# A change to a kernel

A Trainium2 kernel in Tile for eight cores. Each change is traced through the code before it is run; then its result is given, and at the end why.

## The kernel

This version passes the check below.

~~~python
import numpy as np
import ml_dtypes
import concourse.bass as bass
import concourse.tile as tile
from concourse import mybir
from concourse.replica_groups import PhysicalAddress, get_dma_mask_from_physical, logical_to_physical_core_id
BF = mybir.dt.bfloat16
F32 = mybir.dt.float32
AF = mybir.ActivationFunctionType
OP = mybir.AluOpType
GROUPS = [list(range(8))]
EPS = 1e-5
def input_shard_spec():
    c8 = ("core_a", "core_b", "hbm")
    return {
        "L0_attn_hidden_states": (c8, None, None),
        "L0_ffn_W1": (None, c8, None),
        "L0_ffn_W2": (None, None, c8),
    }
def _consts():
    p = np.arange(128)
    ident = np.eye(128, dtype=np.float32)
    mask = (p[:, None] <= p[None, :]).astype(np.float32)
    neg = np.where(p[:, None] < p[None, :], -1e30, 0.0).astype(np.float32)
    sel = np.zeros((128, 8), np.float32)
    for i in range(128):
        if i % 32 < 24:
            sel[i, i % 8] = -1.0
    return np.concatenate([ident, mask, sel, neg, np.tile(np.eye(32, dtype=np.float32), (4, 1))], axis=1).astype(ml_dtypes.bfloat16)
LAT = 0.12
def _patterns():
    hi = (np.arange(512) % 128 >= 64).astype(np.float32)
    c = np.ones((128, 512), np.float32)
    c[27::32] = -1e30 * hi
    lo = np.broadcast_to((np.arange(256) % 128 < 64).astype(np.float32), (64, 256))
    return c.astype(ml_dtypes.bfloat16), np.ascontiguousarray(lo).astype(ml_dtypes.bfloat16)
class Job:
    __slots__ = ("eng", "cost", "fn", "deps", "alloc", "free", "prio", "aset", "batch", "lat", "end", "start", "n")
    def __init__(self, eng, cost, fn, deps, alloc, free, prio, aset, batch, lat):
        self.eng, self.cost, self.fn, self.deps = eng, cost, fn, [d for d in deps if d is not None]
        self.alloc, self.free, self.prio, self.aset, self.batch, self.lat = alloc, free, prio, aset, batch, lat
        self.end = self.start = None
class Plan:
    def __init__(self, slots):
        self.jobs = []
        self.slots = {k: [0.0] * n for k, n in slots.items()}
        self.left = {}
    def job(self, eng, cost, fn, deps=(), alloc=(), free=(), prio=50, aset=None, batch=None, lat=LAT):
        j = Job(eng, cost, fn, deps, alloc, free, prio, aset, batch, lat)
        j.n = len(self.jobs)
        self.jobs.append(j)
        if batch is not None:
            self.left[batch] = self.left.get(batch, 0) + 1
        return j
    def run(self):
        t_eng = {}
        cur_set, lock, mode = None, None, None
        todo, outs, wait, rdy = [], {}, {}, {}
        for j in self.jobs:
            ds = set(j.deps)
            wait[j] = len(ds)
            for d in ds:
                outs.setdefault(d, []).append(j)
            if not ds:
                todo.append(j)
                rdy[j] = 0.0
        order = []
        while todo:
            best = {}
            for j in todo:
                est = max(t_eng.get(j.eng, 0.0), rdy[j])
                ok = True
                for p in j.alloc:
                    if not self.slots[p]:
                        ok = False
                        break
                    est = max(est, min(self.slots[p]))
                if not ok:
                    continue
                key = est
                if j.eng == "P" and j.aset != mode:
                    key = est + 0.1
                if j.eng == "A":
                    if lock is not None and j.batch != lock and j.aset is not None:
                        continue
                    if j.aset is not None and j.aset != cur_set and j.batch is None:
                        key = est + 1.5
                b = best.get(j.eng)
                now = t_eng.get(j.eng, 0.0)
                k = (max(key, now + 0.15), j.prio, j.n)
                if b is None or k < b[0]:
                    best[j.eng] = (k, est, j)
            assert best, [(j.n, j.eng) for j in todo][:20]
            k, est, j = min(best.values(), key=lambda v: (v[1], v[0]))
            cost = j.cost
            if j.eng == "A" and j.aset is not None and j.aset != cur_set:
                cost += 1.29
                cur_set = j.aset
            if j.eng == "P" and j.aset != mode:
                cost += 0.11
                mode = j.aset
            if j.batch is not None:
                self.left[j.batch] -= 1
                lock = j.batch if self.left[j.batch] else None
            for p in j.alloc:
                self.slots[p].remove(min(self.slots[p]))
            j.start = est
            j.end = est + cost
            t_eng[j.eng] = j.end
            for p in j.free:
                self.slots[p].append(j.end + j.lat)
            todo.remove(j)
            order.append(j)
            for o in outs.get(j, ()):
                wait[o] -= 1
                if not wait[o]:
                    rdy[o] = max([0.0] + [d.end + (d.lat if d.eng != o.eng else 0.02) for d in o.deps])
                    todo.append(o)
        self.finish = max(j.end for j in order)
        for j in order:
            if j.fn is not None:
                j.fn()
        return order
def bc(ap, shape):
    return ap.to_broadcast(shape)
def kernel(tc: tile.TileContext, ins: dict, outs: list) -> None:
    nc = tc.nc
    V, S, G, T = nc.vector, nc.scalar, nc.gpsimd, nc.tensor
    x_in = ins["L0_attn_hidden_states"]
    Wi = ins["L0_attn_W_in"]
    out = outs[0]
    csg_d, ilo_d = (nc.inline_tensor(a, name=n) for a, n in zip(_patterns(), ("csg_d", "ilo_d")))
    cst_d = nc.inline_tensor(_consts(), name="cst_d")
    from contextlib import ExitStack
    es = ExitStack()
    with es:
        P = es.enter_context(tc.tile_pool(name="persist", bufs=1))
        WP = es.enter_context(tc.tile_pool(name="wp", bufs=4))
        R2 = es.enter_context(tc.tile_pool(name="rot", bufs=2))
        H1 = es.enter_context(tc.tile_pool(name="hp", bufs=1))
        DG = es.enter_context(tc.tile_pool(name="dgp", bufs=4))
        U4P = es.enter_context(tc.tile_pool(name="u4p", bufs=2))
        WQ = es.enter_context(tc.tile_pool(name="wqp", bufs=1))
        R3 = es.enter_context(tc.tile_pool(name="rot3", bufs=3))
        DR = es.enter_context(tc.tile_pool(name="dr", bufs=1, space=bass.MemoryType.DRAM))
        BIG = es.enter_context(tc.tile_pool(name="big", bufs=2, space=bass.MemoryType.PSUM))
        MED = es.enter_context(tc.tile_pool(name="med", bufs=2, space=bass.MemoryType.PSUM))
        FF = es.enter_context(tc.tile_pool(name="ff", bufs=2, space=bass.MemoryType.PSUM))
        SSDP = lambda n: 60 + 2 * n
        U4G = (3, 4, 6, 5, 7)
        plan = Plan({"U4": 1, "WQ": 1, "d4": 1, "WP": 4, "BIG": 2, "MED": 2, "FF": 2, "u": 3, "E": 2, "g1": 3, "dg": 4, "M0": 2, "M1": 2, "h": 1, "d2": 2, "M2": 2})
        J = plan.job
        pe = lambda cols: cols * 0.52e-3
        def pt(shape, dt, name):
            return P.tile(shape, dt, name=name)
        x0 = pt([128, 2, 256], BF, "x0")
        cst = pt([128, 424], BF, "cst")
        ident = cst[:, 0:128]
        mask = cst[:, 128:256]
        sel = cst[:, 256:264]
        neg = cst[:, 264:392]
        st1 = pt([124, 128], BF, "st1")
        st2 = pt([34, 512], BF, "st2")
        st4 = pt([128, 128], BF, "st4")
        st5 = pt([8, 128], BF, "st5")
        w4 = pt([128, 136], BF, "w4")
        I4 = cst[:, 392:424]
        st3 = pt([10, 128], BF, "st3")
        Ah = pt([64, 1], BF, "Ah")
        dtb = pt([64, 1], BF, "dtb")
        Dbc = pt([128, 64], BF, "Dbc")
        b2 = pt([6, 256], BF, "b2")
        wst = U4P.tile([128, 4, 1040], BF, tag="U4", name="U4")[:].rearrange("p g x -> p (g x)")
        w1s = wst[:, 0:1536].rearrange("p (i d) -> p i d", i=6)
        w2s = wst[:, 1536:3072].rearrange("p (i a h) -> p i a h", i=6, a=2)
        w16 = pt([128, 2, 320], BF, "w16")
        wo = pt([128, 32, 256], BF, "wo")
        ones = pt([128, 1], BF, "ones")
        zt = pt([128, 512], BF, "zt")
        neghalf = pt([128, 1], F32, "neghalf")
        identf = pt([64, 64], F32, "identf")
        xn = pt([128, 2, 256], BF, "xn")
        xnT = pt([128, 2, 256], BF, "xnT")
        pc = pt([128, 134], F32, "pc")
        cw = pt([128, 34, 4], BF, "cw")
        Dc = pt([128, 32], F32, "Dc")
        mine = {}
        wff = [pt([128, 8, 2, 4, 128], BF, f"wff{i}") for i in range(3)]
        dtT = pt([64, 384], F32, "dtT")
        edec = pt([64, 128], BF, "edec")
        n127 = pt([64, 1], F32, "n127")
        Af = pt([64, 1], F32, "Af")
        csg = pt([128, 2, 256], BF, "csg")
        mov = pt([128, 2, 8, 256], BF, "mov")
        dtt = pt([128, 3, 64], F32, "dtt")
        xT = pt([128, 34, 256], BF, "xT")
        dtx = pt([128, 2, 4096], BF, "dtx")
        cbm = pt([128, 3, 128], BF, "cbm")
        sz = pt([128, 32, 256], BF, "sz")
        fin0 = pt([128, 2, 256], F32, "fin0")
        fin = [xn[:, a, :] for a in range(2)]
        csd = DR.tile([8, 4, 8, 256], BF, name="csd")
        decd = DR.tile([64, 128], BF, name="decd")
        yg = sz
        sq = xT
        b1c = pc[:, 0:48]
        cbc = pc[:, 48:82]
        nwc = pc[:, 82:114]
        gc = pc[:, 114:124]
        lbc = pc[:, 124:134]
        SP = nc.sync
        DL = 1.6
        gate = [None]
        def dma(**kw):
            ins_ = SP.dma_start(**kw)
            if gate[0] is not None:
                tc.add_manual_dep(ins_.ins, gate[0].name, mybir.DependencyInfo(
                    mybir.DependencyClass.Sync, mybir.DependencyReason.DATA), reason="send first")
                gate[0] = None
        def load(kb, fn, deps=(), alloc=(), prio=50, eng="SP", n=1):
            return J(eng, max(kb / 330.0, 0.2 * n), fn, deps, alloc, (), prio, lat=DL)
        j_x = load(128, lambda: dma(out=x0[:], in_=x_in[0].rearrange("(a p) d -> p a d", p=128)), prio=0)
        j_cst = load(100, lambda: dma(out=cst[:], in_=cst_d[:, :]), prio=1)
        small = []
        def ld_small():
            q = nc.scalar
            q.dma_start(st2[:], ins["L0_attn_conv_w"][:, :].rearrange("(r p) k -> r (p k)", p=128))
            q.dma_start(st1[48:82, :], ins["L0_attn_conv_b"][:].rearrange("(r p) -> r p", p=128))
            q.dma_start(st1[0:48, :], ins["L0_ffn_B1"][:, :].rearrange("i (r p) -> (i r) p", p=128))
            q.dma_start(st1[82:114, :], ins["L0_attn_norm_w"][:].rearrange("(r p) -> r p", p=128))
            q.dma_start(st1[114:124, :], ins["L0_ffn_LN_G"][:, :].rearrange("i (r p) -> (i r) p", p=128))
            q.dma_start(st3[:], ins["L0_ffn_LN_B"][:, :].rearrange("i (r p) -> (i r) p", p=128))
            q.dma_start(dtb[:], ins["L0_attn_dt_bias"][:].rearrange("(p o) -> p o", o=1))
            q.dma_start(Ah[:], ins["L0_attn_A"][:].rearrange("(p o) -> p o", o=1))
        j_sm = J("A", 0.8, ld_small, prio=0, lat=6.2)
        def ld_w12(j):
            dma(out=w2s[:, 2 * j:2 * j + 2].rearrange("p i a h -> p (i a) h"),
                in_=ins["L0_ffn_W2"][2 * j:2 * j + 2].rearrange("i (a p) h -> p (i a) h", p=128))
            dma(out=w1s[:, 2 * j:2 * j + 2], in_=ins["L0_ffn_W1"][2 * j:2 * j + 2].rearrange("i h d -> h i d"))
        Wv = Wi[:, :].rearrange("(a p) c -> p a c", p=128)
        wc = {}
        def ld_w(c):
            if c == 16:
                t = w16
                n = 320
            else:
                t = WP.tile([128, 2, 512], BF, tag="w", name="w")
                n = 512
            dma(out=t[:], in_=Wv[:, :, c * 512:c * 512 + n])
            wc[c] = t
        j_w = {}
        j_w12 = {}
        chunks = []
        ORD = [0, 2, 1, 3, 4, 6, 5, 7]
        for g in ORD:
            chunks += [8 + g, g]
        def ldw(c, prio):
            j_w[c] = load(264 if c < 16 else 165, lambda: ld_w(c), alloc=["WP"] if c < 16 else [], prio=prio)
        ldw(16, 3)
        j_w12[0] = load(264, lambda: ld_w12(0), prio=2, n=2)
        for k in range(4):
            ldw(chunks[k], 4 + k)
        j_b2 = load(6, lambda: dma(out=b2[:], in_=ins["L0_ffn_B2"][:, :]), prio=9)
        def ld_w4():
            cv = ins["L0_attn_conv_w"][:, :].rearrange("(G c) k -> G (c k)", c=32)
            dma(out=st4[:], in_=cv[0:128])
            dma(out=st5[:], in_=cv[128:136])
        j_st4 = load(40, ld_w4, prio=10, n=2)
        j_w12[1] = load(264, lambda: ld_w12(1), prio=9, n=2)
        for k in range(4, 8):
            ldw(chunks[k], 6 + k)
        j_w12[2] = load(264, lambda: ld_w12(2), prio=15, n=2)
        for k in range(8, 16):
            ldw(chunks[k], 12 + k)
        j_D = load(32, lambda: dma(out=Dbc[:], in_=ins["L0_attn_D"][:].partition_broadcast(128)), prio=17)
        j_wo = []
        for k in range(4):
            def f(k=k):
                dma(out=wo[:, 8 * k:8 * k + 8, :], in_=
                             ins["L0_attn_W_out"][1024 * k:1024 * (k + 1), :].rearrange("(r p) d -> p r d", p=128))
            j_wo.append(load(524, f, prio=40 + k))
        def consts():
            V.memset(ones[:], 1.0)
            V.memset(neghalf[:], -0.5)
            V.memset(zt[:], 0.0)
        j_c0 = J("V", 0.4, consts, prio=0)
        def f_warm():
            wt = BIG.tile([128, 2, 512], F32, tag="big", name="warm")
            for k in range(10):
                T.matmul(wt[:, k % 2, :], zt[:, 0:128], zt[:], start=True, stop=True)
        J("P", 4.3, f_warm, [j_c0], ["BIG"], ["BIG"], prio=0)
        def f_csg():
            dma(out=csg[:], in_=csg_d[:, :].rearrange("p (r t) -> p r t", r=2))
            dma(out=csd[:, 3, :, :], in_=ilo_d[:, :].rearrange("(g e) t -> g e t", g=8))
        j_csg = J("SP", 0.6, f_csg, prio=16)
        j_c1 = J("V", 0.1, lambda: V.tensor_copy(identf[:], cst[0:64, 0:64]), [j_cst], prio=5)
        def ve_of(var_ap, tag, scale):
            ve = R3.tile([128, 1], F32, tag="ve" + tag, name="ve")
            V.tensor_scalar(ve[:], var_ap, scale, EPS, OP.mult, OP.add)
            return ve
        def pow_of(ve, tag):
            rs = R3.tile([128, 1], F32, tag="rs" + tag, name="rs")
            G.tensor_tensor(rs[:], ve[:], neghalf[:], OP.pow)
            return rs
        def layernorm_jobs(src, dst, deps, prio, free=(), src_fn=None):
            box = {}
            def f1():
                s = src()
                st = R3.tile([128, 6], F32, tag="bst", name="bst")
                V.bn_stats(st[:], s)
                ag = R3.tile([128, 2], F32, tag="bag", name="bag")
                V.bn_aggr(ag[:], st[:])
                box["ag"] = ag
                box["ve"] = ve_of(ag[:, 1:2], "l", 1.0)
            def f2():
                box["rs"] = pow_of(box["ve"], "l")
            def f3():
                V.tensor_scalar(dst(), src(), box["ag"][:, 0:1], box["rs"][:], OP.subtract, OP.mult)
            a = J("V", 0.73, f1, deps, prio=prio)
            b = J("G", 0.51, f2, [a], prio=prio)
            return J("V", 0.45, f3, [b], free=free, prio=prio)
        j_xnT = []
        for a in range(2):
            ln = layernorm_jobs(lambda a=a: x0[:, a, :], lambda a=a: xn[:, a, :], [j_x, j_c0], 1)
            box = {}
            def ft(a=a, box=box):
                tp = FF.tile([128, 2, 128], BF, tag="ff", name="tp")
                for d in range(2):
                    T.transpose(tp[:, d, :], xn[:, a, 128 * d:128 * d + 128], ident)
                box["tp"] = tp
            jt = J("P", 0.2, ft, [ln, j_cst], ["FF"], prio=1)
            j_xnT.append(J("V", 0.25, lambda a=a, box=box: V.tensor_copy(xnT[:, :, 128 * a:128 * a + 128], box["tp"][:]),
                           [jt], free=["FF"], prio=1))
        def vecs():
            vp = MED.tile([128, 512], BF, tag="med", name="vp")
            T.transpose(vp[:, 0:124], st1[:, :], ident[0:124, 0:124])
            T.transpose(vp[:, 124:134], st3[:, :], ident[0:10, 0:10])
            st2v = st2[:].rearrange("r (p k) -> r k p", k=4)
            for k in range(4):
                T.transpose(vp[:, 134 + 34 * k:168 + 34 * k], st2v[:, k, :], ident[0:34, 0:34])
            B["vp"] = vp
        B = {}
        j_vp = J("P", 0.4, vecs, [j_sm, j_cst], ["MED"], prio=2)
        def vecs2():
            vp = B["vp"]
            V.tensor_copy(cw[:].rearrange("p r k -> p k r"), vp[:, 134:270].rearrange("p (k r) -> p k r", k=4))
            V.tensor_copy(pc[:], vp[:, 0:134])
        j_pc = J("V", 0.45, vecs2, [j_vp], free=["MED"], prio=2)
        def dcs():
            Dv = Dbc[:].rearrange("p (c two) -> p two c", two=2)
            V.tensor_copy(Dc[0:64, :], Dv[0:64, 0, :])
            V.tensor_copy(Dc[64:128, :], Dv[64:128, 1, :])
        j_dc = J("V", 0.3, dcs, [j_sm, j_D], prio=60)
        cc = es.enter_context(tc.collective(replica_groups=GROUPS, shared_outs=[w[:] for w in wff], sems=3)) if False else None
        j_ff = []
        bcs = {}
        for j in range(3):
            last = None
            cps = []
            for l in range(2):
                box = {}
                def f1(j=j, l=l, box=box):
                    i = 2 * j + l
                    wp = MED.tile([128, 4, 128], BF, tag="med", name="wp")
                    for d in range(2):
                        T.transpose(wp[:, d, :], w1s[:, i, 128 * d:128 * d + 128], ident)
                        T.transpose(wp[:, 2 + d, :], w2s[:, i, d, :], ident)
                    box["wp"] = wp
                def f2(j=j, l=l, box=box):
                    if l == 0:
                        mine[j] = R2.tile([128, 2, 4, 128], BF, tag="mine", name="mine")
                    V.tensor_copy(mine[j][:, l], box["wp"][:])
                jt = J("P", 0.28, f1, [j_w12[j], j_cst] + cps[-1:], ["MED"], ["U4"] if (j, l) == (2, 1) else (), prio=3)
                cps.append(J("V", 0.35, f2, [jt] + cps[-1:], free=["MED"], prio=3))
            def ft(j=j):
                if j == 0:
                    B["cc_cm"] = tc.collective(replica_groups=GROUPS, shared_outs=[w[:] for w in wff], sems=3)
                    B["cc"] = B["cc_cm"].__enter__()
                c = B["cc"]
                inc = c.remote_dma_broadcast_einops(
                    wff[j][:].rearrange("p r l k h -> p r (l k h)"),
                    mine[j][:].rearrange("p l k h -> p (l k h)"),
                    remote_sem=c.sems[j], repeat="R p f -> S p R f")
                gate[0] = c.last_trigger.ins if hasattr(c.last_trigger, "ins") else c.last_trigger
                c.wait_inc(c.sems[j], inc, acquire=[wff[j][:]])
                if j == 2:
                    B["cc_cm"].__exit__(None, None, None)
            cuts = (3, 8, 12)
            jt = J("G", 0.2, ft, cps + [j_w[chunks[cuts[j] - 1]]], prio=0)
            j_ff.append(J("SP", 6.2, None, [jt], prio=0, lat=1.2))
            for c in chunks[cuts[j]:]:
                j_w[c].deps.append(j_ff[j])
            if j < 2:
                j_w12[j + 1].deps.append(j_ff[j])
            if j == 0:
                for jj in [j_b2, j_D, j_st4] + j_wo:
                    jj.deps.append(j_ff[0])
        def f_dt():
            dps = MED.tile([64, 256], F32, tag="med", name="dps")
            for a in range(2):
                T.matmul(dps[:], w16[:, a, 256:320], xnT[:, a, :], start=a == 0, stop=a == 1)
            B["dps"] = dps
        j_dt = J("P", pe(512), f_dt, j_xnT + [j_w[16]], ["MED"], prio=4)
        j_sp = J("A", 0.36, lambda: S.activation(dtT[:, 0:256], B["dps"][:], AF.Softplus, bias=dtb[:]), [j_dt, j_sm],
                 free=["MED"], prio=1, aset="P")
        def f_cs():
            dA = R3.tile([64, 256], F32, tag="g1", name="dA")
            V.tensor_copy(Af[:], Ah[:])
            V.tensor_scalar(dA[:], dtT[:, 0:256], Af[:], None, OP.mult)
            cs = R3.tile([64, 256], F32, tag="g1", name="cs")
            B["cs"] = cs
            spl = R2.tile([64, 3, 256], BF, tag="E", name="spl")
            B["spl"] = spl
            V.tensor_tensor_scan(cs[:], bc(ones[0:64, 0:1], [64, 256]), dA[:], 0.0, OP.mult, OP.add)
            r1 = R3.tile([64, 256], F32, tag="g1", name="r1")
            r2 = R3.tile([64, 256], F32, tag="g1", name="r2")
            V.tensor_scalar(n127[:], cs[:, 127:128], -1.0, None, OP.mult)
            V.tensor_copy(spl[:, 0, :], cs[:])
            V.tensor_tensor(r1[:], cs[:], spl[:, 0, :], OP.subtract)
            V.tensor_copy(spl[:, 1, :], r1[:])
            V.tensor_tensor(r2[:], r1[:], spl[:, 1, :], OP.subtract)
            V.tensor_copy(spl[:, 2, :], r2[:])
        j_cs = J("V", 3.25, f_cs, [j_sp, j_sm], prio=20)
        def f_dec():
            cs = B["cs"]
            S.activation(dtT[:, 256:384], cs[:, 0:128], AF.Exp, bias=cs[:, 127:128], scale=-1.0)
            S.activation(edec[:], cs[:, 128:256], AF.Exp, bias=n127[:])
        j_dec = J("A", 0.6, f_dec, [j_cs], prio=1, aset="E")
        j_decd = J("SP", 0.2, lambda: dma(out=decd[:, :], in_=edec[:]), [j_dec], prio=31, lat=2.0)
        def f_d2():
            t = MED.tile([128, 64], F32, tag="med", name="d2p")
            T.transpose(t[:], dtT[:, 256:384], identf[:])
            B["d2p"] = t
        j_d2p = J("P", 0.12, f_d2, [j_dec, j_c1], ["MED"], prio=40)
        j_d2 = J("V", 0.15, lambda: V.tensor_copy(dtt[:, 2, :], B["d2p"][:]), [j_d2p], free=["MED"], prio=40)
        def f_csd():
            cv = csd[:].rearrange("(q r) s e t -> q r s e t", r=2)
            for s in range(3):
                dma(out=csd[:, s, :, :], in_=B["spl"][:, s, :])
            for q in range(4):
                dma(out=mov[32 * q + 24:32 * q + 28, :, :, :].rearrange("p r e t -> p r (e t)"),
                    in_=cv[q].rearrange("r s e t -> s r (e t)"))
                dma(out=csg[32 * q:32 * q + 24, :, :], in_=cv[q, :, 0:3].rearrange("r s e t -> (s e) r t"))
        def f_mov(r):
            G.tensor_copy(mov[:, r], bc(sel.unsqueeze(2), [128, 8, 256]))
        j_mv = [J("G", 1.9, lambda r=r: f_mov(r), [j_cst, j_ff[0]] + j_xnT, prio=45) for r in range(2)]
        j_csd = J("SP", 5.5, f_csd, [j_cs, j_csg] + j_mv, prio=30, lat=2.0)
        def f_dtp():
            dtp = MED.tile([128, 2, 64], F32, tag="med", name="dtp")
            for c in range(2):
                T.transpose(dtp[:, c, :], dtT[:, 128 * c:128 * c + 128], identf[:])
            B["dtp"] = dtp
        j_dtp = J("P", 0.15, f_dtp, [j_sp, j_c1], ["MED"], prio=5)
        j_dtt = J("V", 0.25, lambda: V.tensor_copy(dtt[:, 0:2, :], B["dtp"][:]), [j_dtp], free=["MED"], prio=5)
        cur = [xnT]
        cur_j = j_xnT
        j_fin0 = []
        FP = 10
        for i in range(6):
            box = {}
            w = wff[i // 2]
            l = i % 2
            gel = []
            for hp in range(4):
                def f1(i=i, hp=hp, box=box, w=w, l=l):
                    if hp == 0:
                        box["cur"] = cur[0]
                        box["h"] = H1.tile([128, 8, 256], BF, tag="h", name="h")
                    ph = FF.tile([128, 2, 256], F32, tag="ff", name="ph")
                    for e in range(2):
                        for d in range(2):
                            T.matmul(ph[:, e, :], w[:, 2 * hp + e, l, d, :], box["cur"][:, d, :], start=d == 0, stop=d == 1)
                    box[hp] = ph
                def f2(i=i, hp=hp, box=box):
                    for e in range(2):
                        rr = 2 * hp + e
                        S.activation(box["h"][:, rr, :], box[hp][:, e, :], AF.Gelu, bias=b1c[:, 8 * i + rr:8 * i + rr + 1])
                jm = hp0 = J("P", pe(1024), f1, list(cur_j) + [j_ff[i // 2]] + ([hp0] if hp else []), ["FF"] + (["h"] if hp == 0 else []), prio=FP)
                gel.append(J("A", 0.72, f2, [jm, j_pc], free=["FF"], prio=FP, aset="G", batch=i))
            nj = []
            for a in range(2):
                bx = {}
                def f3(i=i, a=a, box=box, bx=bx, w=w, l=l):
                    ts = slice(128 * a, 128 * a + 128)
                    if a == 0:
                        cur[0] = R2.tile([128, 2, 256], BF, tag="cur", name="cur") if i < 5 else None
                    box["nxt"] = cur[0]
                    po = FF.tile([128, 256], F32, tag="ff", name="po")
                    T.matmul(po[:], bc(ident[0:6, i:i + 1], [6, 128]), b2[:], start=True, stop=False)
                    for d in range(2):
                        T.matmul(po[:, 128 * d:128 * d + 128], box["cur"][:, d, ts], ident, start=False, stop=False,
                                 skip_group_check=True)
                    for rr in range(8):
                        T.matmul(po[:], box["h"][:, rr, ts], w[:, rr, l, 2:4, :].rearrange("p a b -> p (a b)"),
                                 start=False, stop=rr == 7)
                    bx["po"] = po
                jm = m0 = J("P", 1.4, f3, gel + [j_b2] + ([m0] if a else []), ["FF"], ["h"] if a == 1 else (), prio=FP)
                if i < 5:
                    def fd(bx=bx):
                        if "xh" not in bx:
                            bx["xh"] = R2.tile([128, 256], BF, tag="xh", name="xh")
                        return bx["xh"][:]
                    ln = layernorm_jobs(lambda bx=bx: bx["po"][:], fd, [jm], FP, free=["FF"])
                    def f4(bx=bx):
                        tp = FF.tile([128, 2, 128], BF, tag="ff", name="tp")
                        for d in range(2):
                            T.transpose(tp[:, d, :], bx["xh"][:, 128 * d:128 * d + 128], ident)
                        bx["tp"] = tp
                    def f5(i=i, a=a, bx=bx, box=box):
                        ts = slice(128 * a, 128 * a + 128)
                        for d in range(2):
                            V.tensor_scalar(box["nxt"][:, d, ts], bx["tp"][:, d, :], gc[:, 2 * i + d:2 * i + d + 1],
                                            lbc[:, 2 * i + d:2 * i + d + 1], OP.mult, OP.add)
                    jt = J("P", pe(256), f4, [ln], ["FF"], prio=FP)
                    nj.append(J("V", 0.62, f5, [jt], free=["FF"], prio=FP))
                else:
                    def f6(a=a, bx=bx):
                        V.tensor_tensor(fin0[:, a, :], bx["po"][:], x0[:, a, :], OP.add)
                    j_fin0.append(J("V", 0.35, f6, [jm], free=["FF"], prio=FP))
            cur_j = nj
        def f_w4():
            wp4 = MED.tile([128, 136], BF, tag="med", name="wp4")
            T.transpose(wp4[:, 0:128], B["sp4"][:], ident)
            T.transpose(wp4[:, 128:136], B["sp5"][:], ident[0:8, 0:8])
            B["wp4"] = wp4
        def f_w4p():
            for nm, s, m in (("sp4", st4, 128), ("sp5", st5, 8)):
                B[nm] = P.tile([m, 128], BF, name=nm)
                V.tensor_copy(B[nm][:].rearrange("G (k c) -> G k c", k=4), s[:].rearrange("G (c k) -> G k c", k=4))
        j_w4b = J("V", 0.4, f_w4p, [j_st4], prio=25)
        j_w4a = J("P", 0.2, f_w4, [j_w4b, j_cst], ["MED"], prio=25)
        j_w4 = J("V", 0.2, lambda: V.tensor_copy(w4[:], B["wp4"][:]), [j_w4a], free=["MED"], prio=25)
        def wcol(col, a, n=128):
            c = col // 512
            return wc[c][:, a, col - 512 * c:col - 512 * c + n]
        def conv_group(cts, prio):
            n = len(cts)
            box = {}
            c = 8 + cts[0] // 4
            u4 = cts[0] < 32 and cts[0] // 4 in U4G
            def f1(e0):
                if e0 == 0:
                    box["up"] = BIG.tile([128, 4, 256], F32, tag="big", name="up")
                for e in range(e0, e0 + 2):
                    ct = cts[e]
                    for a in range(2):
                        T.matmul(box["up"][:, e, :], box["wq"][:, a, 128 * e:128 * e + 128] if u4 else wcol(4096 + 128 * ct, a), xnT[:, a, :], start=a == 0, stop=a == 1)
            def f2(e0):
                if e0 == 0:
                    box["u"] = R3.tile([128, 4, 260], BF, tag="u", name="u")
                    V.memset(box["u"][:, :, 0:4], 0.0)
                V.tensor_copy(box["u"][:, e0:e0 + 2, 4:260], box["up"][:, e0:e0 + 2, :])
            j0 = j_w[c]
            if u4:
                def f0():
                    box["wq"] = WQ.tile([128, 2, 512], BF, tag="wq", name="wq")
                    G.tensor_copy(box["wq"][:].rearrange("p a (e c g) -> p (a e) c g", e=4, g=4),
                                  wc[c][:].rearrange("p a (e g c) -> p (a e) c g", e=4, g=4))
                j0 = J("G", 1.91, f0, [j_w[c]], ["WQ"], ["WP"], prio=prio)
            j1s, j2s = [], []
            for e0 in range(0, n, 2):
                last = e0 + 2 == n
                j1s.append(J("P", pe(1024), lambda e0=e0: f1(e0), j_xnT + [j0] + j1s[-1:], ["BIG"] if e0 == 0 else (),
                             (["WQ"] if u4 else ["WP"] if c < 16 else ()) if last else (), prio=prio))
                j2s.append(J("V", 0.62, lambda e0=e0: f2(e0), [j1s[-1]] + j2s[-1:], ["u"] if e0 == 0 else (),
                             ["BIG"] if last else (), prio=prio))
            j2 = j2s[-1]
            js, jms = [], []
            if u4:
                gi = cts[0] // 4
                def d1():
                    box["d4"] = WQ.tile([128, 16, 32], BF, tag="d4", name="d4")
                    G.tensor_tensor(box["d4"][:], bc(I4.unsqueeze(1), [128, 16, 32]),
                                    bc(w4[:, 16 * gi:16 * gi + 16].unsqueeze(2), [128, 16, 32]), OP.mult)
                jd = J("G", 1.05, d1, [j_w4], ["d4"], prio=prio)
                jx = []
                for k in range(4):
                    def d2(k=k):
                        if k == 0:
                            box["U"] = U4P.tile([128, 4, 1040], BF, tag="U4", name="U4")
                        dma(out=box["U"][32 * k:32 * k + 32, :, 0:1036],
                            in_=box["u"][:].rearrange("p e t -> p (e t)")[:, k + 1:k + 1037])
                    jx.append(J("SP", 0.76, d2, [j2] + jx[-1:], ["U4"] if k == 0 else (), ["u"] if k == 3 else (), prio=prio, lat=2.0))
                def d3():
                    cp = BIG.tile([128, 4, 256], F32, tag="big", name="cp")
                    for e in range(4):
                        for g in range(4):
                            T.matmul(cp[32 * g:32 * g + 32, e, :], box["d4"][:, 4 * e + g, :],
                                     box["U"][:, g, 260 * e:260 * e + 256], start=True, stop=True)
                    box["cp"] = cp
                jm = J("P", 0.56, d3, [jd] + jx, ["BIG"], ["U4", "d4"], prio=prio - 1, aset="C")
                for e, ct in enumerate(cts):
                    def d4(e=e, ct=ct):
                        S.activation(xT[:, ct, :], box["cp"][:, e, :], AF.Silu, bias=cbc[:, ct:ct + 1])
                    js.append(J("A", 0.36, d4, [jm, j_pc], free=["BIG"] if e == 3 else (), prio=prio, aset="S"))
            for e, ct in () if u4 else enumerate(cts):
                def f3(e=e, ct=ct):
                    dg = DG.tile([128, 4, 128], BF, tag="dg", name="dg")
                    G.tensor_tensor(dg[:], bc(ident.unsqueeze(1), [128, 4, 128]),
                                    bc(cw[:, ct, :].unsqueeze(2), [128, 4, 128]), OP.mult)
                    box["dg", e] = dg
                def f4(e=e, ct=ct):
                    if e == 0:
                        box["cp"] = BIG.tile([128, 4, 256], F32, tag="big", name="cp")
                    for k in range(4):
                        T.matmul(box["cp"][:, e, :], box["dg", e][:, k, :], box["u"][:, e, k + 1:k + 257],
                                 start=k == 0, stop=k == 3)
                def f5(e=e, ct=ct):
                    S.activation(xT[:, ct, :], box["cp"][:, e, :], AF.Silu, bias=cbc[:, ct:ct + 1])
                jd = J("G", 1.0, f3, [j_pc], ["dg"], prio=prio)
                last = e == n - 1
                jm = J("P", pe(1024), f4, [jd, j2s[e // 2]] + jms[-1:], ["BIG"] if e == 0 else (), ["dg"] + (["u"] if last else []), prio=prio - 1)
                jms.append(jm)
                js.append(J("A", 0.36, f5, [jm], free=["BIG"] if last else (), prio=prio, aset="S"))
            if cts[0] >= 32:
                return js
            def f6():
                tp = MED.tile([128, 2, 512], BF, tag="med", name="xtp")
                for c_ in range(2):
                    for e, ct in enumerate(cts):
                        T.transpose(tp[:, c_, 128 * e:128 * e + 128], xT[:, ct, 128 * c_:128 * c_ + 128], ident)
                box["tp"] = tp
            def f7(c_):
                c0 = cts[0]
                V.tensor_tensor(
                    dtx[:, c_, 128 * c0:128 * c0 + 512].rearrange("p (h q) -> p h q", q=64),
                    box["tp"][:, c_].rearrange("p (h q) -> p h q", q=64),
                    bc(dtt[:, c_, 2 * c0:2 * c0 + 8].unsqueeze(2), [128, 8, 64]), OP.mult)
            jt = J("P", pe(1024), f6, js, ["MED"], prio=prio - 1)
            j7 = J("V", 0.6, lambda: f7(0), [jt, j_dtt], prio=prio)
            return J("V", 0.6, lambda: f7(1), [j7], free=["MED"], prio=prio)
        def z_group(zg, prio):
            box = {}
            def f1(e0):
                if e0 == 0:
                    box["zp"] = BIG.tile([128, 4, 256], F32, tag="big", name="zp")
                for e in range(e0, e0 + 2):
                    for a in range(2):
                        T.matmul(box["zp"][:, e, :], wcol(512 * zg + 128 * e, a), xnT[:, a, :], start=a == 0, stop=a == 1)
            def f2():
                S.activation(sz[:, 4 * zg:4 * zg + 4, :], box["zp"][:], AF.Silu)
            j0 = J("P", pe(1024), lambda: f1(0), j_xnT + [j_w[zg]], ["BIG"], prio=prio)
            j1 = J("P", pe(1024), lambda: f1(2), [j0], (), ["WP"], prio=prio)
            return J("A", 0.91, f2, [j1], free=["BIG"], prio=prio, aset="S")
        j_bc = conv_group([32, 33], 21)
        def f_cb():
            cbp = MED.tile([128, 3, 128], F32, tag="med", name="cbp")
            BT = xT[:, 32, :]
            CT = xT[:, 33, :]
            for b, (jc, ic) in enumerate([(0, 0), (1, 1), (0, 1)]):
                T.matmul(cbp[:, b, :], BT[:, 128 * jc:128 * jc + 128], CT[:, 128 * ic:128 * ic + 128], start=True, stop=True)
            B["cbp"] = cbp
        def f_cb2():
            cbp = B["cbp"]
            V.tensor_tensor(cbm[:, 0:2, :], cbp[:, 0:2, :], bc(mask.unsqueeze(1), [128, 2, 128]), OP.mult)
            V.tensor_copy(cbm[:, 2, :], cbp[:, 2, :])
        j_cb = J("P", pe(384), f_cb, j_bc, ["MED"], prio=30)
        j_cbm = J("V", 0.55, f_cb2, [j_cb], free=["MED"], prio=30)
        j_cv, j_z = {}, {}
        for k, g in enumerate(ORD):
            j_cv[g] = conv_group([4 * g + e for e in range(4)], 22 + 4 * k)
            j_z[g] = z_group(g, 23 + 4 * k)
        j_nw = []
        for k8 in range(4):
            jn = None
            for k2 in range(8 * k8, 8 * k8 + 8, 2):
                def f(k2=k2):
                    G.tensor_tensor(wo[:, k2:k2 + 2, :], wo[:, k2:k2 + 2, :],
                                    bc(nwc[:, k2:k2 + 2].unsqueeze(2), [128, 2, 256]), OP.mult)
                jn = J("G", 1.1, f, [j_wo[k8], j_pc, jn], prio=110)
            j_nw.append(jn)
        j_o = {0: [], 1: []}
        j_sq = {0: [], 1: []}
        acc = {}
        def ssd_unit(r, qp, half, prio, split):
            Ms = {}
            x = 4 * r + 2 * half
            ct_of = lambda s: 8 * (2 * qp + s // 2) + x + s % 2
            for b in range(2):
                box = {}
                def f1(b=b, box=box):
                    lp = BIG.tile([128, 2, 512], F32, tag="big", name="lp")
                    for qi in range(2):
                        q = 2 * qp + qi
                        T.matmul(lp[:, qi, :], csg[32 * q:32 * q + 28, r, 128 * b:128 * b + 128],
                                 mov[32 * q:32 * q + 28, r, 4 * half:4 * half + 4, 128 * b:128 * b + 128],
                                 start=True, stop=False)
                    for qi in range(2):
                        ps = slice(64 * qi, 64 * qi + 64)
                        lv = lp[:, qi, :].rearrange("p (e i) -> p e i", e=4)
                        for jh in range(2):
                            T.matmul(lv[64 * jh:64 * jh + 64, :, 64 * jh:64 * jh + 64], neg[ps, 64 * qi:64 * qi + 64],
                                     bc(ident[ps, 64 * qi:64 * qi + 64].unsqueeze(1), [64, 4, 64]),
                                     start=False, stop=True)
                    box["lp"] = lp
                def f2(b=b, box=box):
                    E = R2.tile([128, 8, 128], BF, tag="E", name="E")
                    S.activation(E[:], box["lp"][:].rearrange("p q (e i) -> p (q e) i", e=4), AF.Exp)
                    box["E"] = E
                def f3(b=b, box=box):
                    M = R2.tile([128, 8, 128], BF, tag=f"M{b}", name="M")
                    V.tensor_tensor(M[:], box["E"][:], bc(cbm[:, b, :].unsqueeze(1), [128, 8, 128]), OP.mult)
                    Ms[b] = M
                j1 = J("P", 0.52, f1, [j_csd], ["BIG"], prio=prio - 1, aset="L")
                j2 = J("A", 0.91, f2, [j1], ["E"], ["BIG"], prio=prio, aset="E")
                Ms["j", b] = J("V", 0.6, f3, [j2, j_cbm], [f"M{b}"], ["E"], prio=prio)
            def g1():
                t = WP.tile([128, 2, 512], BF, tag="w", name="eb")
                dma(out=t[:], in_=
                    decd[:].rearrange("(q x) i -> q (x i)", x=16)[2 * qp:2 * qp + 2, 256 * x:256 * x + 512]
                    .partition_broadcast(128))
                Ms["eb"] = t
            def g2():
                M = R2.tile([128, 8, 128], BF, tag="M2", name="M")
                V.tensor_tensor(M[:], Ms["eb"][:].rearrange("p q (e i) -> p (q e) i", e=4),
                                bc(cbm[:, 2, :].unsqueeze(1), [128, 8, 128]), OP.mult)
                Ms[2] = M
            je = J("SP", 0.9, g1, [j_decd], ["WP"], prio=prio, lat=2.0)
            Ms["j", 2] = J("V", 0.6, g2, [je, j_cbm], ["M2"], ["WP"], prio=prio)
            d2, jd2 = {}, {}
            for h in range(2):
                def fd2(h=h):
                    c0 = ct_of(2 * h)
                    t = R2.tile([128, 2, 128], BF, tag="d2", name="d2")
                    G.tensor_tensor(t[:].rearrange("p c (h d) -> p (c h) d", d=64),
                                    dtx[:, 0, 128 * c0:128 * c0 + 256].rearrange("p (h d) -> p h d", d=64),
                                    bc(dtt[:, 2, 2 * c0:2 * c0 + 4].unsqueeze(2), [128, 4, 64]), OP.mult)
                    d2[h] = t
                jd2[h] = J("G", 0.56, fd2, [j_cv[2 * (2 * qp + h) + r], j_d2], ["d2"], prio=prio)
            parts = [((0, 1, 2, 3), (0,)), ((0, 1, 2, 3), (1,))] if split else [((0, 1), (0, 1)), ((2, 3), (0, 1))]
            for pi, (qs, al) in enumerate(parts):
                nq, na = len(qs), len(al)
                if nq == 4:
                    pick = lambda t, tv: t[:, 0:32, :].rearrange("p (q x) t -> p q x t", x=8)[:, 2 * qp:2 * qp + 2, x:x + 2, tv]
                else:
                    pick = lambda t, tv, c0=ct_of(qs[0]): t[:, c0:c0 + 2, tv]
                tv = slice(128 * al[0], 128 * al[-1] + 128)
                box = {}
                def f4(qs=qs, al=al, na=na, nq=nq, box=box):
                    yp = MED.tile([128, nq, 128 * na], F32, tag="med", name="yp")
                    for si, q in enumerate(qs):
                        ct = ct_of(q)
                        for b, st, sp in ((0, True, True), (2, True, False), (1, False, True)):
                            a = min(b, 1)
                            if a not in al:
                                continue
                            ao = 128 * (a - al[0])
                            for hh in range(2):
                                hd = 2 * ct + hh
                                T.matmul(yp[64 * hh:64 * hh + 64, si, ao:ao + 128],
                                         d2[q // 2][:, q % 2, 64 * hh:64 * hh + 64] if b == 2 else dtx[:, b, 64 * hd:64 * hd + 64],
                                         Ms[b][:, 2 * q + hh, :], start=st, stop=sp)
                    box["yp"] = yp
                def f5(sis, qs=qs, na=na, nq=nq, tv=tv, box=box):
                    if 0 in sis:
                        box["g1"] = R3.tile([128, nq, 128 * na], BF, tag="g1", name="g1")
                    for si in sis:
                        ct = ct_of(qs[si])
                        V.scalar_tensor_tensor(box["g1"][:, si, :], xT[:, ct, tv], Dc[:, ct:ct + 1],
                                               box["yp"][:, si, :], OP.mult, OP.add)
                def f5b(pick=pick, tv=tv, nq=nq, box=box):
                    g1 = box["g1"][:] if nq == 2 else box["g1"][:].rearrange("p (q c) t -> p q c t", q=2)
                    V.tensor_tensor(pick(yg, tv), g1, pick(sz, tv), OP.mult)
                def f6(pick=pick, tv=tv):
                    if split:
                        S.activation(pick(sq, tv), pick(yg, tv), AF.Square)
                    else:
                        G.tensor_tensor(pick(sq, tv), pick(yg, tv), pick(yg, tv), OP.mult)
                def f7(qs=qs, al=al):
                    if not acc:
                        for a in range(2):
                            acc[a] = FF.tile([128, 512], F32, tag="ff", name=f"op{a}")
                            T.matmul(acc[a][:, 0:257], zt[:, 0:128], zt[:, 0:257], start=True, stop=False)
                    for q in qs:
                        k = ct_of(q)
                        for a in al:
                            T.matmul(acc[a][:, 0:256], yg[:, k, 128 * a:128 * a + 128], wo[:, k, :], start=False, stop=False,
                                     skip_group_check=True)
                def f8(qs=qs, al=al):
                    for q in qs:
                        k = ct_of(q)
                        for a in al:
                            T.matmul(acc[a][:, 256:257], sq[:, k, 128 * a:128 * a + 128], ones[:],
                                     start=False, stop=False, skip_group_check=True)
                bs = [0] if al == (0,) else [2, 1] if al == (1,) else [0, 1, 2]
                dj = [jd2[q // 2] for q in qs] if 2 in bs else []
                fr = []
                if 2 in bs:
                    fr += ["d2"] * len(set(dj))
                if split:
                    fr += ["M0"] if al == (0,) else ["M1", "M2"]
                elif pi == 1:
                    fr += ["M0", "M1", "M2"]
                j4 = J("P", pe(256 * len(bs) if not split else 512 * len(bs)), f4,
                       [Ms["j", b] for b in bs] + [j_cv[ct_of(q) // 4] for q in qs] + dj, ["MED"], fr, prio=prio - 1, aset="Y")
                hn = (nq + 1) // 2
                c5 = 0.4 if na == 2 else 0.55
                j5 = J("V", c5, lambda f5=f5, hn=hn: f5(range(hn)), [j4, j_dc], prio=prio)
                j5 = J("V", c5, lambda f5=f5, hn=hn, nq=nq: f5(range(hn, nq)), [j5], free=["MED"], prio=prio)
                j5 = J("V", 0.36, f5b, [j5] + [j_z[ct_of(q) // 4] for q in qs], prio=prio)
                j6 = J(*(("A", 0.6) if split else ("G", 1.11)), f6, [j5], prio=prio)
                o0 = j_o[0][:1]
                j7 = J("P", pe(1024), f7, [j5] + [j_nw[ct_of(q) // 8] for q in qs] + j_fin0 + o0, [] if o0 else ["FF", "FF"], prio=prio + 20)
                j8 = J("P", 0.09, f8, [j6, (o0 or [j7])[0]], prio=prio + 21)
                for a in al:
                    j_o[a].append(j7)
                    j_sq[a].append(j8)
        n = 0
        for qp in range(2):
            for r in range(2):
                for half in range(2):
                    ssd_unit(r, qp, half, SSDP(n), n == 7)
                    n += 1
        rs_ = {}
        j_f = []
        for a in range(2):
            def f_ss(a=a):
                T.matmul(acc[a][:, 0:257], zt[:, 0:128], zt[:, 0:257], start=False, stop=True)
            def f1(a=a):
                rs_["ve", a] = ve_of(acc[a][:, 256:257], "o", 1.0 / 4096)
            def f2(a=a):
                rs_[a] = pow_of(rs_["ve", a], "o")
            def f3(a=a):
                V.scalar_tensor_tensor(fin[a], acc[a][:, 0:256], rs_[a][:], fin0[:, a, :], OP.mult, OP.add)
            j_ss = J("P", 0.14, f_ss, j_sq[a] + j_o[a], prio=90 if a else 20)
            j1 = J("V", 0.07, f1, [j_ss], prio=50 if a else 20)
            j2 = J("G", 0.5, f2, [j1], prio=50 if a else 20)
            j_f.append(J("V", 0.4, f3, [j2] + j_fin0, prio=50 if a else 20))
        every = [wff[a][:].rearrange("p r l k h -> p (r l k h)")[:, 0:2048].rearrange("p (r f) -> p r f", r=8) for a in range(2)]
        def arms(fn0, fnr):
            for arm in tc.SwitchCoreId([mybir.EngineType.Pool], n=128):
                rank = arm.logical % 8
                if rank == 0:
                    fn0(sum(get_dma_mask_from_physical(logical_to_physical_core_id(arm.logical + k), arm.pa.phys).bit_count()
                            for k in range(1, 8)))
                elif fnr is not None:
                    dst = logical_to_physical_core_id(arm.logical - rank)
                    pa = PhysicalAddress.from_phys(dst, node_id=arm.node_id_4)
                    fnr(rank, dict(pid=pa.pnc, routing_id=pa.rid, dma_engine_mask=get_dma_mask_from_physical(arm.pa.phys, dst)))
        def f_send(a):
            if a == 0:
                B["co_cm"] = tc.collective(replica_groups=GROUPS, shared_outs=every, sems=2)
                B["co"] = B["co_cm"].__enter__()
            cc = B["co"]
            def own(n):
                if a == 0:
                    cc.wait_entry_barrier(synchronizes=every)
                G.tensor_copy(every[a][:, 0, :], fin[a])
                if a == 1:
                    cc.wait_inc(cc.sems[1], n, acquire=[every[1]])
            arms(own, lambda rank, kw: cc.remote_dma(every[a][:, rank, :], fin[a], remote_sem=cc.sems[a], **kw))
            if a == 1:
                B["co_cm"].__exit__(None, None, None)
        def f_wait():
            cc = B["co"]
            arms(lambda n: cc.wait_inc(cc.sems[0], n, acquire=[every[0]]), None)
        def store(a):
            nc.sync.dma_start(out[:, 128 * a:128 * a + 128, :].rearrange("r p d -> p r d"), every[a])
        j_s0 = J("G", 1.5, lambda: f_send(0), j_f[:1], prio=20)
        j_w0 = J("G", 0.4, f_wait, [j_s0] + j_sq[1], prio=20, lat=0.1)
        J("SP", 1.5, lambda: store(0), [j_w0], prio=20)
        J("G", 5.0, lambda: f_send(1), [j_w0] + j_f)
        ET = mybir.EngineType
        with tc.manual_schedule(engines={ET.PE, ET.Activation, ET.DVE, ET.SP, ET.Pool}):
            order = plan.run()
        store(1)
~~~

## The check

Each version is built for the chip and then run in the instruction-level simulator with its race detector on. The run must end, and the outputs must be finite and agree with the reference within bounds. A version can fail by a data race, a semaphore race, a deadlock, NaN or inf, wrong values, a read of memory that it has not written, or a refusal by the build. The simulator fills memory that was never written with NaN and refuses most reads of bytes that still belong to an earlier tile. Tile gives a tile its slot at its first write; tiles of one tag take their slots in the order in which the code first writes them, while other ready work may be reordered; a deadlock over slots is found when the kernel is built. The race detector takes semaphore waits and drains, with what follows from them, as order. Queue order serves between TensorE's matmuls and transposes, except in the row-tile case below; on another engine it does not order a compute instruction's write after an earlier compute instruction's read, whatever the distance. It also counts as data races, when nothing orders them, two engines on one PSUM bank and 32-partition quadrant, reads included; two matmuls from different row tiles of one tiling mode into one bank and quadrant; and two Pool instructions in which different Q7 cores both read or both write the same 16 partitions, the cores being counted from each operand's start partition. A wait on an engine's compute instruction covers its earlier compute instructions. Most reads of SBUF or PSUM bytes last written under another tensor's name are refused, padding included.

## Change 1, to the kernel above

~~~diff
--- before.py
+++ after.py
@@ -34,6 +34,33 @@
     c[27::32] = -1e30 * hi
     lo = np.broadcast_to((np.arange(256) % 128 < 64).astype(np.float32), (64, 256))
     return c.astype(ml_dtypes.bfloat16), np.ascontiguousarray(lo).astype(ml_dtypes.bfloat16)
+_RANK = (
+    134, 233, 95, 197, 262, 293, 158, 433, 118, 146, 19, 4, 8, 22, 77, 163, 162, 196, 75, 199, 66, 170, 63, 203,
+    372, 108, 266, 164, 427, 213, 34, 234, 263, 99, 277, 182, 143, 125, 100, 138, 444, 107, 322, 330, 47, 122, 460, 320,
+    377, 389, 206, 278, 52, 279, 126, 193, 102, 70, 12, 16, 96, 62, 20, 242, 35, 111, 265, 113, 165, 308, 356, 381,
+    396, 410, 577, 472, 183, 130, 17, 121, 416, 93, 260, 291, 120, 49, 36, 5, 33, 72, 78, 24, 1, 0, 31, 6,
+    14, 23, 50, 76, 48, 55, 180, 40, 57, 43, 127, 215, 554, 71, 39, 275, 247, 209, 59, 116, 131, 395, 112, 101,
+    222, 418, 421, 464, 144, 295, 334, 369, 333, 394, 353, 488, 192, 11, 81, 2, 152, 30, 139, 3, 166, 145, 141, 243,
+    272, 119, 32, 58, 18, 205, 140, 178, 37, 323, 69, 208, 156, 149, 314, 9, 29, 27, 21, 7, 10, 74, 84, 267,
+    51, 53, 214, 545, 352, 61, 362, 82, 288, 15, 123, 237, 559, 514, 424, 219, 332, 270, 175, 56, 220, 45, 103, 67,
+    195, 90, 225, 217, 172, 147, 302, 200, 367, 280, 216, 268, 174, 154, 229, 289, 168, 264, 94, 440, 282, 137, 64, 230,
+    44, 110, 167, 160, 361, 286, 357, 273, 319, 151, 244, 114, 185, 241, 105, 236, 253, 287, 290, 297, 449, 312, 397, 171,
+    13, 285, 315, 46, 190, 310, 245, 445, 232, 541, 438, 259, 177, 271, 239, 97, 303, 346, 392, 365, 345, 393, 227, 338,
+    73, 420, 128, 189, 294, 284, 207, 109, 89, 300, 306, 254, 129, 68, 255, 317, 256, 292, 38, 161, 28, 92, 261, 304,
+    173, 248, 204, 407, 467, 153, 98, 318, 88, 269, 461, 80, 221, 179, 60, 83, 87, 327, 155, 364, 250, 169, 198, 150,
+    403, 246, 132, 413, 187, 452, 567, 351, 349, 532, 329, 348, 354, 358, 115, 534, 360, 485, 575, 305, 223, 530, 494, 510,
+    555, 201, 527, 398, 490, 406, 497, 391, 462, 313, 469, 344, 486, 343, 65, 468, 252, 238, 326, 465, 54, 521, 281, 504,
+    428, 133, 463, 25, 106, 42, 188, 91, 157, 26, 384, 135, 401, 505, 529, 533, 548, 475, 506, 531, 512, 402, 471, 212,
+    557, 371, 451, 386, 457, 117, 181, 41, 142, 79, 331, 211, 86, 85, 231, 342, 136, 374, 431, 489, 550, 578, 569, 474,
+    502, 311, 507, 573, 448, 228, 309, 549, 378, 363, 336, 240, 307, 325, 350, 414, 321, 400, 283, 589, 491, 583, 459, 274,
+    340, 299, 399, 538, 359, 411, 335, 426, 435, 387, 341, 430, 368, 339, 159, 429, 373, 522, 546, 425, 565, 496, 366, 477,
+    458, 466, 226, 492, 513, 419, 301, 390, 328, 379, 355, 375, 518, 498, 191, 453, 480, 422, 224, 184, 539, 553, 380, 412,
+    450, 370, 296, 542, 525, 446, 432, 447, 443, 408, 483, 481, 437, 376, 235, 455, 324, 186, 298, 508, 337, 478, 104, 148,
+    251, 404, 258, 482, 423, 473, 441, 124, 439, 202, 523, 556, 405, 580, 499, 500, 588, 493, 276, 249, 560, 515, 442, 562,
+    347, 210, 176, 561, 576, 476, 382, 571, 509, 436, 417, 388, 454, 484, 383, 516, 434, 540, 584, 581, 552, 524, 536, 409,
+    316, 543, 574, 585, 572, 511, 520, 519, 517, 495, 563, 456, 503, 558, 526, 568, 537, 218, 385, 194, 479, 257, 470, 590,
+    528, 570, 579, 587, 586, 415, 501, 566, 535, 592, 547, 591, 487, 544, 564, 582, 551,
+)
 class Job:
     __slots__ = ("eng", "cost", "fn", "deps", "alloc", "free", "prio", "aset", "batch", "lat", "end", "start", "n")
     def __init__(self, eng, cost, fn, deps, alloc, free, prio, aset, batch, lat):
@@ -48,6 +75,7 @@
     def job(self, eng, cost, fn, deps=(), alloc=(), free=(), prio=50, aset=None, batch=None, lat=LAT):
         j = Job(eng, cost, fn, deps, alloc, free, prio, aset, batch, lat)
         j.n = len(self.jobs)
+        j.prio = _RANK[j.n]
         self.jobs.append(j)
         if batch is not None:
             self.left[batch] = self.left.get(batch, 0) + 1
~~~

### Trace

1. Hunk 1 adds the tuple `_RANK` of integers. Hunk 2 adds `j.prio = _RANK[j.n]` in `Plan.job`, so the `prio` passed by every call is overwritten. No tile, shape, bank, semaphore, tag or index inside a job is altered; only the order in which `run` picks jobs, and so the emission order of all engines.

2. Is the tuple long enough? It has 24 rows of 24 and one of 17, which is 593 entries, indices 0 to 592. Jobs up to `j_c1`: 34. Layer norm and `xnT`: 2 x 5, giving 44. `j_vp`, `j_pc`, `j_dc`: 47. Weight broadcast: 3 x 6, giving 65. From `j_dt` to `j_dtt`: 12, giving 77. FFN: 5 x 20 + 12 = 112, giving 189. `w4`: 192. Conv [32,33]: 2 + 6 = 8, giving 200. `cb`: 202. Three plain groups of 19, five U4 groups of 18, eight z groups of 3: 171, giving 373. `j_nw`: 389. SSD: 8 x 24 = 192, giving 581. Tail: 8 + 4, giving 593. The last `j.n` is 592, in range.

3. Can a job now run before its producer? `todo.append(o)` happens only when `wait[o]` reaches 0, so `deps` still bind. The test is whether an edge existed only through the old `prio`. `f_cs` reads `ones` with deps `[j_sp, j_sm]`: `j_sp` <- `j_dt` <- `j_xnT` <- layer norm <- `j_c0`. `f_dec` reads `cs` through `j_cs`. `f_csd` writes rows of `mov` and `csg` over what `f_mov` and `f_csg` filled; its deps are `[j_cs, j_csg] + j_mv`. SSD `f1` reads `neg`; `j_csd` reaches `j_cst` through `j_mv`. `d1` reads `I4` and `w4` through `j_w4`. Each closes on a dep chain.

4. Is shared Python state order-sensitive? `cur[0]` is set in `f3` at `a == 0` and read at `a == 1`; `([m0] if a else [])` orders these, and the next layer waits on both `nj`. `acc` is filled by the first `f7`; later `j7` carry `o0 = j_o[0][:1]`, and `j8` carries that or its own `j7`. So the one that declares `["FF", "FF"]` is the one that allocates. `B["cc_cm"]` opens at j = 0: `j_w12[j + 1].deps.append(j_ff[j])` makes the three sends sequential, so exit at j = 2 is last. `f_send(0)` comes after `j_f[0]`, after `j_fin0`, hence after that exit. `f_send(1)` depends on `j_w0`.

5. In-place aliases: `sq = xT` and `yg = sz`. `f6` writes `xT` for its `ct` after `j5`, whose `f5` read it; the transposes reading that `ct` lie in `j_cv`, a dep of `j4`. `fin` overwrites `xn` at the end, after `j_fin0`. `every` reuses `wff[0]` and `wff[1]`; on each core `f_send(0)`, which opens that collective, comes after its own `j_f[0]`, after all its FFN matmuls. No rank alters these.

6. Does slot accounting still match emission? `run` removes a slot when the allocating job is picked and appends it when the freeing job is picked, and the functions run in that order. So a tile's release is emitted before its slot's next tile. Uncounted tiles: `f_cs` makes four tiles of tag `g1` with three slots; `r2` takes over `dA`, whose last reader is the scan above it. Its `spl` takes a slot of `E`, and every counted user of `E` follows `j_csd`, the last reader of `spl`. `wst` holds one of two `U4` slots, counted by `"U4": 1` and freed by job (2,1). All waits point backwards in one linear order, so engines cannot wait in a circle.

7. Can the planner itself stall at `assert best`? The `dg` jobs depend only on `j_pc`, so ranks decide who takes the 4 slots. Conv [32,33] has jobs 194 and 197, ranks 225 and 147. Group 0 has 206, 209, 212, 215: 229, 264, 282, 230. Group 2 has 228, 231, 234, 237: 185, 236, 290, 312. Group 1 has 250, 253, 256, 259: 438, 271, 303, 365. First trip: 147, 185, 225, 229. The [32,33] pair frees two; 230 and 236 enter. Group 0 e0 frees one and 264 enters; its e1 frees one and 271 (group 1 e1) enters. Held now: group 2 e0 and e1, group 0 e3, group 1 e1; group 0 e2 waits. Does that lock? Group 2 needs chunk 10, which is `chunks[2]`, before the first cut; its e0 and e1 run in the second `BIG` slot and let in 282 and 290. Last trip: group 1 e1, e2, e3 hold three and e0 (438) takes the fourth. No stall here.

8. Does `dtp` (job 75, rank 472) starve while two `xtp` tiles hold `MED`? Their `j7` needs `j_dtt`, so that would stall. Rank only breaks ties inside `now + 0.15`; TensorE has gaps during the 6.2 us `j_ff` waits, while `xtp` also needs DMA, dg and Silu first. `dtp` needs only `j_sp` and `j_c1`. A stall is not indicated, though the exact time is not simulated here.

9. `WP` is shared by chunks and `eb`. The eb jobs 395, 419, 443, 467, 491, 515, 539, 563 have ranks 211, 240, 430, 375, 481, 556, 388, 456. Chunk ranks after the cuts are 8 to 203, apart from 372 for chunk 7, so ready chunks mostly beat eb jobs in a tie. An eb may go while chunks wait on `j_ff`; two `M2` slots then drain two of them. Four stuck eb tiles would stall the planner; this depends on planned times and cannot be settled by hand. A stall would be an assertion at build.

10. `gate[0]` attaches to whichever `dma` is emitted next, always later than the send, so no backward edge. `ld_small` has no deps and nothing else on ScalarE is ready at time 0.

11. Hardware races: PSUM tiles are live in separate banks, and each job's matmul sequence, row tiles included, is unchanged. The PSUM page of the Trainium skill warns of two engines on one bank and quadrant; a bank passes on only after its reader's release, which Tile orders by semaphore. Pool operands all start at partition 0 as before. TensorE and the others get their waits from Tile for the new order.

12. Weighing: no fault is certain. The riskiest place is hold-and-wait over `WP`, `dg` and `MED` in the planner. The `dg` walk closes it for that tag, and `wait[o]` with explicit `deps` closes every data order. The forecast is a pass, with a remaining chance of a planner stall at build.

Verdict before the run: it passes the check (chance of passing: 85 in 100).

### Result

The version deadlocked.

~~~text
concourse.bass_interp.DeadlockException: Deadlock detected!
Tile M_1592 (needed by I-1593, InstTensorTensor from kernel.py::743) is waiting for a slot of tag 'M2' of pool 'rot' (bufs=2); all of that tag's slots are held by M_1148, M_1519.
Tile yp_1598 (needed by I-1599, InstMatmult from kernel.py::778) is waiting for a slot of tag 'med' of pool 'med' (bufs=2); all of that tag's slots are held by xtp_1548, yp_1560.
If the tiles on a line above must be live at the same time, raise bufs= for their tag or give some of them another tag.
Core 0, ins I-1594, InstTensorScalarPtr from kernel.py::787 deadlocked waiting for instruction I-1593, InstTensorTensor from kernel.py::743 to start in instruction I-1594
Core 0, ins I-1597, InstTensorTensor from kernel.py::791 deadlocked waiting for instruction I-1594, InstTensorScalarPtr from kernel.py::787 to complete in instruction I-1597
Core 0, ins I-1600, InstMatmult from kernel.py::778 deadlocked waiting for instruction I-1599, InstMatmult from kernel.py::778 to start in instruction I-1600
Core 0, ins I-1601, InstMatmult from kernel.py::778 deadlocked waiting for instruction I-1600, InstMatmult from kernel.py::778 to start in instruction I-1601
Core 0, ins I-1603, InstMatmult from kernel.py::778 deadlocked waiting for instruction I-1601, Inst
~~~

## Trying a fix

Step 6 calls slot counts sound, but `elif pi == 1` frees `M0`, `M1`, `M2` while nothing orders part 0 before part 1. `_RANK` reverses them: unit 4's `f4` jobs 495 and 502 rank 455 and 104. `g2` (I-1593, `M_1592`) then precedes a skipped part's `f4`, likely I-1599, last reader of `M_1148`. That `f4` needs `med`, held by `yp_1560`, whose `f5` (likely I-1594) queues behind I-1593: a circle. The message is cut. A repair must admit a unit only after both parts of the unit two earlier; merely chaining the parts could strand two `d2` slots. Same slip: the last `Silu` frees `BIG` unordered against earlier ones, and `g1`, three slots, is never counted, while `f5b` may await `z_group`.

~~~diff
--- before.py
+++ after.py
@@ -621,5 +621,5 @@
                     def d4(e=e, ct=ct):
                         S.activation(xT[:, ct, :], box["cp"][:, e, :], AF.Silu, bias=cbc[:, ct:ct + 1])
-                    js.append(J("A", 0.36, d4, [jm, j_pc], free=["BIG"] if e == 3 else (), prio=prio, aset="S"))
+                    js.append(J("A", 0.36, d4, [jm, j_pc] + (js if e == 3 else []), free=["BIG"] if e == 3 else (), prio=prio, aset="S"))
             for e, ct in () if u4 else enumerate(cts):
                 def f3(e=e, ct=ct):
@@ -640,5 +640,5 @@
                 jm = J("P", pe(1024), f4, [jd, j2s[e // 2]] + jms[-1:], ["BIG"] if e == 0 else (), ["dg"] + (["u"] if last else []), prio=prio - 1)
                 jms.append(jm)
-                js.append(J("A", 0.36, f5, [jm], free=["BIG"] if last else (), prio=prio, aset="S"))
+                js.append(J("A", 0.36, f5, [jm] + (js if last else []), free=["BIG"] if last else (), prio=prio, aset="S"))
             if cts[0] >= 32:
                 return js
@@ -701,6 +701,9 @@
         j_sq = {0: [], 1: []}
         acc = {}
+        units = []
         def ssd_unit(r, qp, half, prio, split):
             Ms = {}
+            before = units[-2] if len(units) > 1 else []
+            units.append([])
             x = 4 * r + 2 * half
             ct_of = lambda s: 8 * (2 * qp + s // 2) + x + s % 2
@@ -730,5 +733,5 @@
                     V.tensor_tensor(M[:], box["E"][:], bc(cbm[:, b, :].unsqueeze(1), [128, 8, 128]), OP.mult)
                     Ms[b] = M
-                j1 = J("P", 0.52, f1, [j_csd], ["BIG"], prio=prio - 1, aset="L")
+                j1 = J("P", 0.52, f1, [j_csd] + before, ["BIG"], prio=prio - 1, aset="L")
                 j2 = J("A", 0.91, f2, [j1], ["E"], ["BIG"], prio=prio, aset="E")
                 Ms["j", b] = J("V", 0.6, f3, [j2, j_cbm], [f"M{b}"], ["E"], prio=prio)
@@ -744,5 +747,5 @@
                                 bc(cbm[:, 2, :].unsqueeze(1), [128, 8, 128]), OP.mult)
                 Ms[2] = M
-            je = J("SP", 0.9, g1, [j_decd], ["WP"], prio=prio, lat=2.0)
+            je = J("SP", 0.9, g1, [j_decd] + before, ["WP"], prio=prio, lat=2.0)
             Ms["j", 2] = J("V", 0.6, g2, [je, j_cbm], ["M2"], ["WP"], prio=prio)
             d2, jd2 = {}, {}
@@ -755,5 +758,5 @@
                                     bc(dtt[:, 2, 2 * c0:2 * c0 + 4].unsqueeze(2), [128, 4, 64]), OP.mult)
                     d2[h] = t
-                jd2[h] = J("G", 0.56, fd2, [j_cv[2 * (2 * qp + h) + r], j_d2], ["d2"], prio=prio)
+                jd2[h] = J("G", 0.56, fd2, [j_cv[2 * (2 * qp + h) + r], j_d2] + before, ["d2"], prio=prio)
             parts = [((0, 1, 2, 3), (0,)), ((0, 1, 2, 3), (1,))] if split else [((0, 1), (0, 1)), ((2, 3), (0, 1))]
             for pi, (qs, al) in enumerate(parts):
@@ -821,10 +824,11 @@
                     fr += ["M0", "M1", "M2"]
                 j4 = J("P", pe(256 * len(bs) if not split else 512 * len(bs)), f4,
-                       [Ms["j", b] for b in bs] + [j_cv[ct_of(q) // 4] for q in qs] + dj, ["MED"], fr, prio=prio - 1, aset="Y")
+                       [Ms["j", b] for b in bs] + [j_cv[ct_of(q) // 4] for q in qs] + [j_z[ct_of(q) // 4] for q in qs] + dj, ["MED"], fr, prio=prio - 1, aset="Y")
+                units[-1].append(j4)
                 hn = (nq + 1) // 2
                 c5 = 0.4 if na == 2 else 0.55
-                j5 = J("V", c5, lambda f5=f5, hn=hn: f5(range(hn)), [j4, j_dc], prio=prio)
+                j5 = J("V", c5, lambda f5=f5, hn=hn: f5(range(hn)), [j4, j_dc], ["g1"], prio=prio)
                 j5 = J("V", c5, lambda f5=f5, hn=hn, nq=nq: f5(range(hn, nq)), [j5], free=["MED"], prio=prio)
-                j5 = J("V", 0.36, f5b, [j5] + [j_z[ct_of(q) // 4] for q in qs], prio=prio)
+                j5 = J("V", 0.36, f5b, [j5] + [j_z[ct_of(q) // 4] for q in qs], free=["g1"], prio=prio)
                 j6 = J(*(("A", 0.6) if split else ("G", 1.11)), f6, [j5], prio=prio)
                 o0 = j_o[0][:1]
~~~

At most two units now hold `M0`, `M1` and `M2`, so no early free can place a write ahead of its slot's last reader. `E`, `d2` and `g1` then always drain, and the `lp` tiles in `BIG` once `j_cbm` is done. The job count stays 593, so `_RANK` still fits. The new edges shift planned times, so a stall over `dg`, `WP` or `BIG` before the units remains possible, as does a second fault that this one hid. A pass is more likely. Chance of passing: 77 in 100.

The patched version was refused by the build.

~~~text
AssertionError: [(336, 'G'), (357, 'G'), (316, 'SP')]
~~~

### A second try, on top of the first

The `M2` message has gone, but no run took place: the shifted plan stalls at `assert best`, so the new edges likely exposed this second fault. Recounted, 316 is group 6's first `jx`, waiting for `U4`; 336 and 357 are the `d1` jobs of groups 5 and 7, waiting for `d4`. Job 315, group 6's `d1`, rank 413 against 555 and 521, is unlisted though `j_w4` is done: group 6 holds `d4`. Groups 3 and 4 have given theirs back, so group 5 or 7 holds `U4`. Each slot's holder wants the other. `d1` depended on `j_w4` alone and `jx` on `j2` alone. One acquisition order is needed: `u`, then `d4`, then `U4`. The same hold-and-wait threatens `BIG`, held by `up` while `j2` awaits `u`; taking both at the first matmul job closes it.

~~~diff
--- before.py
+++ after.py
@@ -589,7 +589,7 @@
             for e0 in range(0, n, 2):
                 last = e0 + 2 == n
-                j1s.append(J("P", pe(1024), lambda e0=e0: f1(e0), j_xnT + [j0] + j1s[-1:], ["BIG"] if e0 == 0 else (),
+                j1s.append(J("P", pe(1024), lambda e0=e0: f1(e0), j_xnT + [j0] + j1s[-1:], ["BIG", "u"] if e0 == 0 else (),
                              (["WQ"] if u4 else ["WP"] if c < 16 else ()) if last else (), prio=prio))
-                j2s.append(J("V", 0.62, lambda e0=e0: f2(e0), [j1s[-1]] + j2s[-1:], ["u"] if e0 == 0 else (),
+                j2s.append(J("V", 0.62, lambda e0=e0: f2(e0), [j1s[-1]] + j2s[-1:], (),
                              ["BIG"] if last else (), prio=prio))
             j2 = j2s[-1]
@@ -601,5 +601,5 @@
                     G.tensor_tensor(box["d4"][:], bc(I4.unsqueeze(1), [128, 16, 32]),
                                     bc(w4[:, 16 * gi:16 * gi + 16].unsqueeze(2), [128, 16, 32]), OP.mult)
-                jd = J("G", 1.05, d1, [j_w4], ["d4"], prio=prio)
+                jd = J("G", 1.05, d1, [j_w4, j2], ["d4"], prio=prio)
                 jx = []
                 for k in range(4):
@@ -609,5 +609,5 @@
                         dma(out=box["U"][32 * k:32 * k + 32, :, 0:1036],
                             in_=box["u"][:].rearrange("p e t -> p (e t)")[:, k + 1:k + 1037])
-                    jx.append(J("SP", 0.76, d2, [j2] + jx[-1:], ["U4"] if k == 0 else (), ["u"] if k == 3 else (), prio=prio, lat=2.0))
+                    jx.append(J("SP", 0.76, d2, [jd] + jx[-1:], ["U4"] if k == 0 else (), ["u"] if k == 3 else (), prio=prio, lat=2.0))
                 def d3():
                     cp = BIG.tile([128, 4, 256], F32, tag="big", name="cp")
~~~

A holder of `d4` now already has `u` and lacks only `U4`; a holder of `U4` lacks only `BIG`, and `up` drains without waiting for `u`. The job count stays 593, and `jx` still follows `j2` through `jd`. The plan shifts again, so `dg`, `MED`, or `lp` tiles waiting for `j_cbm` could still stall it, and the run beyond the first deadlock is untested. The closed circles outweigh these. Chance of passing: 76 in 100.

The patched version passed the check.

The patched version passes, and it keeps `_RANK`; it was not run on a chip. That I-1599 reads `M_1148` stayed a guess.

- "A repair must admit a unit only after both parts": correct release needs only an edge between the parts, or a release after both.
- "group 5 or 7 holds `U4`": both do; job (2,1) adds a second slot.
- "`E`, `d2` and `g1` then always drain": the jobs that free `E` and `d2` also need `j_cbm`.

More order than needed: `jx` behind `d4` gives up overlapping `U4` copies. The `BIG`, `g1` and `j_z` hunks were not tested alone.

## Why change 1 failed

For a counted slot to be safe under any ranks, dependency edges must place every reader of the old tile before the job that takes the slot next. They can do so through the releasing job, or directly, as the first patch's `before` does. The rule comes from `run`, which appends the slot when the declaring job is picked and checks no reader. Before the change the `j4` jobs of both parts had one `prio`, and the tie-break on `j.n` favoured the first.

The second rule: jobs that hold one kind of slot while waiting for another can stall in a circle, under some ranks, if they do not take the kinds in one order. `d4` and `U4` had none.

On a chip. The build stops while the instructions are being ordered, so no program exists and nothing reaches a chip.

The trace in hindsight. Step 6 went wrong: "So a tile's release is emitted before its slot's next tile." It assumed that the job carrying `free` is the tile's last reader. It tested the uncounted `g1` and `E` tiles of `f_cs`, but never asked this of `fr += ["M0", "M1", "M2"]`.

The printed code showed it. A unit takes 24 jobs from 389, with `j4` at offsets 10 and 17. For units 2 to 5 the ranks of the two parts are 429 and 366, 453 and 380, 455 and 104, 500 and 442, so the rank prefers the second part each time. The deps of `j4` contain no other `j4`.

Step 6's last sentence, "All waits point backwards in one linear order", fails for the same reason: a slot wait can point to a reader emitted later.

Step 12 leaned on a planner stall at `assert best`, over `WP`, `dg` and `MED`. With change 1 alone the planner finished. Its stall came only after the first patch, over `d4` and `U4`, a pair that step 7 did not walk and that the patched version puts in order. Step 2's count of 593 is right.

To carry over. When a change reorders a hand-made schedule that counts slots, check for each declared release that dependency edges, rather than job number or priority alone, place every other reader of that tile before the releasing job or before the job that takes the slot next. Check also that jobs which hold one kind of slot while waiting for another take the kinds in one order.
